# Causal linear attention followed by a top-2 mixture-of-experts feed-forward layer

A Trainium2 kernel in Tile, and a series of changes to it. Each change is traced through the code, then its result is given.

The four sequences of 2048 rows are cut into 16 blocks of 512 rows, and each slot of the main loop interleaves up to three generators: `stage_a` (layer norm and projections), `stage_b` (chunked causal attention with a running state in PSUM) and `stage_c` (output projection and routing). `stage_c` scatters each row by GpSimd DMA into per-expert regions of the DRAM tiles `rows`, and `plan` turns the counts into tiles of 256 rows for one expert. `slot_tiles` fetches those rows and the expert's weights on SP, computes the feed-forward product and stores it to `ys`; `combine` gathers the two results of each row and adds them to the saved `x1`. Tile orders the engines by the tiles they share, SP transfers keep the code's order under `manual_schedule`, and row fetches wait explicitly on the writes listed in `writes`.

## The inputs

The reference program's inputs, by name, type and shape:

~~~text
L0_attn_x: float32 [4, 2048, 256]
L0_attn_mask: int32 [4, 512]
L0_attn_Wq: float32 [256, 256]
L0_attn_bq: float32 [256]
L0_attn_Wk: float32 [256, 256]
L0_attn_bk: float32 [256]
L0_attn_Wv: float32 [256, 256]
L0_attn_bv: float32 [256]
L0_attn_Wo: float32 [256, 256]
L0_attn_bo: float32 [256]
L0_ffn_router_w: float32 [8, 256]
L0_ffn_w1: float32 [8, 512, 256]
L0_ffn_b1: float32 [8, 512]
L0_ffn_w2: float32 [8, 256, 512]
L0_ffn_b2: float32 [8, 256]
~~~

## The kernel

This version passes the check below.

~~~python
from contextlib import ExitStack
import concourse.bass as bass
import concourse.tile as tile
from concourse import mybir
from concourse.bass import ds, ts
from concourse.masks import make_identity, make_upper_triangular
from concourse._compat import with_exitstack
F32 = mybir.dt.float32
I32 = mybir.dt.int32
U32 = mybir.dt.uint32
AF = mybir.ActivationFunctionType
ALU = mybir.AluOpType
AX = mybir.AxisListType
P = 128
HEADS = 16
HD = 16
LN_EPS = 1e-5
DEN_EPS = 1e-6
@with_exitstack
def kernel_body(
    ctx: ExitStack,
    tc: tile.TileContext,
    x: bass.AP,
    wq: bass.AP,
    wk: bass.AP,
    wv: bass.AP,
    wo: bass.AP,
    bq: bass.AP,
    bk: bass.AP,
    bv: bass.AP,
    bo: bass.AP,
    rw: bass.AP,
    w1: bass.AP,
    b1: bass.AP,
    w2: bass.AP,
    b2: bass.AP,
    out: bass.AP,
):
    nc = tc.nc
    B, S, D = x.shape
    E, _, F = w1.shape
    TB = 512
    NT = TB // P
    NCC = D // P
    NFC = F // P
    NB = S // TB
    NG = 4
    HH = HEADS // 2
    W = 32
    ST = 256
    NS = ST // P
    GROUPS = ((0, 12), (12, 16))
    ROUND_ENDS = ((4, 6, 8, 10, 12), (16,))
    group_of = {n: g for g, (lo, hi) in enumerate(GROUPS) for n in range(lo, hi)}
    ROUNDS = []
    for (lo, hi), ends in zip(GROUPS, ROUND_ENDS):
        taken, counts = 0, []
        for n in ends:
            rows_in = 2 * (n - lo) * TB
            upto = max(0, -(-(rows_in - E * (ST - 1)) // ST))
            if n == hi:
                upto = (rows_in + E * (ST - 1)) // ST
            counts.append(upto - taken)
            taken = upto
        ROUNDS.append(counts)
    CAP = [(hi - lo) * TB for lo, hi in GROUPS]
    CAP = [c + ST for c in CAP]
    SPARE = [E * c for c in CAP]
    const = ctx.enter_context(tc.tile_pool(name="const", bufs=1))
    wpool = ctx.enter_context(tc.tile_pool(name="weights", bufs=1))
    att = ctx.enter_context(tc.tile_pool(name="att", bufs=1))
    grp = ctx.enter_context(tc.tile_pool(name="grp", bufs=2))
    moe = ctx.enter_context(tc.tile_pool(name="moe", bufs=2))
    small = ctx.enter_context(tc.tile_pool(name="small", bufs=2))
    dram = ctx.enter_context(tc.tile_pool(name="dram", bufs=1, space=bass.MemoryType.DRAM))
    psum = ctx.enter_context(tc.tile_pool(name="psum", bufs=7, space=bass.MemoryType.PSUM))
    ps_s = ctx.enter_context(tc.tile_pool(name="ps_s", bufs=1, space=bass.MemoryType.PSUM))
    ctx.enter_context(
        tc.manual_schedule(engines={mybir.EngineType.SP})
    )
    def bank(shape, name):
        return psum.tile(shape, F32, tag="ps", name=name)
    blocks = [(b, i * TB) for b in range(B) for i in range(NB)]
    def load_x(n: int):
        b, s0 = blocks[n]
        xt = att.tile([P, NT, D], F32, tag="x", bufs=4, name=f"x_{n}")
        nc.sync.dma_start(xt, x[b, s0 : s0 + TB, :].rearrange("(t p) d -> p t d", p=P))
        return xt
    xs = {0: load_x(0)}
    def load_square(w, name):
        t = wpool.tile([P, NCC, D], F32, tag=name, name=name)
        nc.sync.dma_start(t, w.rearrange("(cc p) o -> p cc o", p=P))
        return t
    wk_sb = load_square(wk, "wk_sb")
    wq_sb = load_square(wq, "wq_sb")
    wv_sb = load_square(wv, "wv_sb")
    wo_sb = load_square(wo, "wo_sb")
    bq_sb = const.tile([P, NCC], F32, tag="bq", name="bq_sb")
    nc.scalar.dma_start(bq_sb, bq)
    bk_sb = const.tile([P, NCC], F32, tag="bk", name="bk_sb")
    nc.scalar.dma_start(bk_sb, bk)
    bv_bc = const.tile([P, D], F32, tag="bv", name="bv_bc")
    nc.scalar.dma_start(bv_bc, bv.partition_broadcast(P))
    bo_bc = const.tile([P, D], F32, tag="bo", name="bo_bc")
    nc.scalar.dma_start(bo_bc, bo.partition_broadcast(P))
    rw_sb = const.tile([P, NCC, W], F32, tag="rw", name="rw_sb")
    nc.vector.memset(rw_sb, 0.0)
    nc.scalar.dma_start(rw_sb[:, :, 0:E], rw.rearrange("(cc p) e -> p cc e", p=P))
    b1_sb = const.tile([P, E * NFC], F32, tag="b1", name="b1_sb")
    nc.scalar.dma_start(b1_sb, b1)
    ident = const.tile([P, P], F32, tag="ident", name="ident")
    make_identity(nc, ident)
    causal = const.tile([P, P], F32, tag="causal", name="causal")
    make_upper_triangular(nc, causal)
    ones = const.tile([P, P], F32, tag="ones", name="ones")
    nc.vector.memset(ones, 1.0)
    before = const.tile([P, P], F32, tag="before", name="before")
    nc.vector.tensor_tensor(before, causal, ident, ALU.subtract)
    own = const.tile([P, HH, HD], F32, tag="own", name="own")
    nc.gpsimd.memset(own, 1.0)
    nc.gpsimd.affine_select(
        out=own, in_=own, compare_op=ALU.is_ge, fill=0.0, base=0,
        pattern=[[-HD, HH], [0, HD]], channel_multiplier=1,
    )
    nc.gpsimd.affine_select(
        out=own, in_=own, compare_op=ALU.is_ge, fill=0.0, base=HD - 1,
        pattern=[[HD, HH], [0, HD]], channel_multiplier=-1,
    )
    heads = const.tile([P, NCC, W], F32, tag="heads", name="heads")
    nc.vector.memset(heads, 0.0)
    for m in range(NCC):
        nc.vector.tensor_copy(heads[:, m, m * HH : (m + 1) * HH], own[:, :, 0])
    spread = const.tile([P, NCC, HH, HD], F32, tag="spread", name="spread")
    nc.gpsimd.memset(spread, 0.0)
    for t in range(NT):
        nc.gpsimd.affine_select(
            out=spread, in_=spread, compare_op=ALU.not_equal, fill=1.0, base=-W * t,
            pattern=[[-HH, NCC], [-1, HH], [0, HD]], channel_multiplier=1,
        )
    parity = const.tile([P, 2], F32, tag="parity", name="parity")
    for par in range(2):
        nc.vector.tensor_reduce(parity[:, par : par + 1], own[:, par::2, 0], AX.X, ALU.add)
    prio = const.tile([P, E], F32, tag="prio", name="prio")
    for e in range(E):
        nc.vector.memset(prio[:, e : e + 1], float(E - e))
    NK = max(max(max(r) for r in ROUNDS), max(CAP) // ST + 1) + 1
    count = const.tile([P, NK], F32, tag="count", name="count")
    nc.gpsimd.iota(
        count, pattern=[[1, NK]], base=0, channel_multiplier=0,
        allow_small_or_imprecise_dtypes=True,
    )
    eps_sb = const.tile([P, 1], F32, tag="eps", name="eps_sb")
    nc.vector.memset(eps_sb, LN_EPS)
    vpads = []
    for i in range(2):
        vp = const.tile([P, NT, HH, 2 * W], F32, tag=f"vpad{i}", name=f"vpad_{i}")
        nc.gpsimd.memset(vp, 0.0)
        vpads.append(vp)
    state_ps = ps_s.tile([P, NCC, P], F32, tag="state", name="state_ps")
    rows = [
        dram.tile([SPARE[g] + ROUNDS[g][-1] * ST, D], F32, tag=f"rows{g}", name=f"rows_{g}")
        for g in range(len(GROUPS))
    ]
    ys = [
        dram.tile([sum(ROUNDS[g]) * ST, D], F32, tag=f"ys{g}", name=f"ys_{g}")
        for g in range(len(GROUPS))
    ]
    x1s = [
        dram.tile([P, NT, D], F32, tag=f"x1d{n}", name=f"x1d_{n}") for n in range(len(blocks))
    ]
    zero = const.tile([P, D], F32, tag="zero", name="zero")
    nc.gpsimd.memset(zero, 0.0)
    writes = {g: [] for g in range(len(GROUPS))}
    AFTER = mybir.DependencyInfo(mybir.DependencyClass.Sync, mybir.DependencyReason.DATA)
    def ins_of(i):
        return getattr(i, "ins", i)
    def apart(inst, key):
        tc.declare_no_dep(inst, group=key, reason="disjoint rows")
        tc.add_to_no_dep_group(key, inst)
    def after(inst, others):
        for o in others:
            tc.add_manual_dep(inst, o.name, AFTER, reason="rows written before")
    def zeros(dst):
        n = dst.shape[0] // P
        return nc.sync.dma_start(
            dst.rearrange("(a p) d -> p a d", p=P),
            zero.unsqueeze(1).to_broadcast([P, n, D]),
        )
    def clear_spare(g: int):
        i = ins_of(zeros(rows[g][SPARE[g] : SPARE[g] + ROUNDS[g][-1] * ST, :]))
        apart(i, f"rows{g}")
        writes[g].append(i)
    def transposed(src, dst, name):
        for cc in range(NCC):
            pt = bank([P, NT, P], f"pt_{name}")
            for t in range(NT):
                nc.tensor.transpose(pt[:, t, :], src[:, t, ts(cc, P)], ident)
            nc.scalar.copy(dst[:, cc, :], pt.rearrange("p t i -> p (t i)"))
    def layernorm(src, dst):
        st = small.tile([P, NT, 6], F32, tag="st", name="st")
        mv = small.tile([P, NT, 2], F32, tag="mv", name="mv")
        for t in range(NT):
            nc.vector.bn_stats(st[:, t, :], src[:, t, :])
            nc.vector.bn_aggr(mv[:, t, :], st[:, t, :])
        rstd = small.tile([P, NT], F32, tag="rstd", name="rstd")
        nc.scalar.activation(rstd, mv[:, :, 1], AF.Sqrt, bias=eps_sb)
        nc.vector.reciprocal(rstd, rstd)
        for t in range(NT):
            nc.vector.tensor_scalar(
                dst[:, t, :], src[:, t, :], mv[:, t, 0:1], rstd[:, t : t + 1],
                ALU.subtract, ALU.mult,
            )
    def elu1(ps, bias, dst):
        ex = att.tile([P, TB], F32, tag="ex", bufs=2, name="ex")
        nc.scalar.activation(ex, ps, AF.Exp, bias=bias)
        re = att.tile([P, TB], F32, tag="re", bufs=2, name="re")
        nc.scalar.activation(re, ps, AF.Relu, bias=bias)
        nc.vector.scalar_tensor_tensor(dst, ex, 1.0, re, ALU.min, ALU.add)
    made = {}
    zlast = [None]
    def stage_a(n: int):
        b, s0 = blocks[n]
        xt = xs.pop(n)
        if n + 1 < len(blocks):
            xs[n + 1] = load_x(n + 1)
        xn = att.tile([P, NT, D], F32, tag="xn", name=f"xn_{n}")
        layernorm(xt, xn)
        nc.gpsimd.tensor_tensor(
            xt, xt, bo_bc.unsqueeze(1).to_broadcast([P, NT, D]), ALU.add
        )
        yield
        xnT = att.tile([P, NCC, TB], F32, tag="xnT", name=f"xnT_{n}")
        transposed(xn, xnT, "xn")
        yield
        qT = att.tile([P, NCC, TB], F32, tag="qT", name=f"qT_{n}")
        kT = att.tile([P, NCC, TB], F32, tag="kT", bufs=2, name=f"kT_{n}")
        for w, bias, dst in ((wk_sb, bk_sb, kT), (wq_sb, bq_sb, qT)):
            for m in range(NCC):
                pp = bank([P, TB], "pp")
                for cc in range(NCC):
                    nc.tensor.matmul(
                        pp, w[:, cc, ts(m, P)], xnT[:, cc, :],
                        start=(cc == 0), stop=(cc == NCC - 1),
                    )
                elu1(pp, bias[:, m : m + 1], dst[:, m, :])
            yield
        z = att.tile([P, NCC, TB], F32, tag="z", name=f"z_{n}")
        carry = small.tile([P, NCC], F32, tag="carry", name=f"carry_{n}")
        for m in range(NCC):
            nc.vector.tensor_tensor_scan(
                z[:, m, :], kT[:, m, :], kT[:, m, :],
                0.0 if s0 == 0 else zlast[0][:, m : m + 1], ALU.add, ALU.bypass,
            )
        nc.vector.tensor_copy(carry, z[:, :, TB - 1])
        zlast[0] = carry
        nc.vector.tensor_tensor(z, z, qT, ALU.mult)
        vp = vpads[n % 2]
        vp_v = vp.rearrange("p t q (s d) -> p t q s d", s=4)[:, :, :, 0::3, :]
        for t2 in range(NT // 2):
            pv = bank([P, 2, D], "pv")
            for j in range(2):
                for cc in range(NCC):
                    nc.tensor.matmul(
                        pv[:, j, :], xnT[:, cc, ts(2 * t2 + j, P)], wv_sb[:, cc, :],
                        start=(cc == 0), stop=(cc == NCC - 1),
                    )
            for j in range(2):
                nc.vector.tensor_tensor(
                    vp_v[:, 2 * t2 + j],
                    pv[:, j, :].rearrange("p (q s d) -> p q s d", s=2, d=HD),
                    bv_bc.rearrange("p (q s d) -> p q s d", s=2, d=HD),
                    ALU.add,
                )
        yield
        k_tok = att.tile([P, NT, D], F32, tag="k_tok", bufs=2, name=f"k_tok_{n}")
        for t2 in range(NT // 2):
            pk = bank([P, 2, D], "pk")
            for j in range(2):
                for m in range(NCC):
                    nc.tensor.transpose(
                        pk[:, j, ts(m, P)], kT[:, m, ts(2 * t2 + j, P)], ident
                    )
            nc.scalar.copy(k_tok[:, 2 * t2 : 2 * t2 + 2, :], pk)
        yield
        pd = bank([P, P], "pd")
        for m in range(NCC):
            for t in range(NT):
                nc.tensor.matmul(
                    pd[W * t : W * t + W, :], heads[:, m, :], z[:, m, ts(t, P)],
                    start=(m == 0), stop=(m == NCC - 1), skip_group_check=True,
                    tile_position=(0, W * t),
                )
        rden = small.tile([P, P], F32, tag="rden", name="rden")
        nc.vector.tensor_scalar_add(rden, pd, DEN_EPS)
        nc.vector.reciprocal(rden, rden)
        qs = att.tile([P, NCC, TB], F32, tag="qs", bufs=2, name=f"qs_{n}")
        prs = [bank([P, NCC, P], f"pr_{t}") for t in range(NT)]
        for m in range(NCC):
            for t in range(NT):
                part = slice(W * t, W * t + W)
                nc.tensor.matmul(
                    prs[t][:, m, :], spread[part, m], rden[part, :], start=True, stop=True,
                    tile_position=(W * t, 0),
                )
        for t in range(NT):
            nc.vector.tensor_tensor(
                qs[:, :, ts(t, P)], qT[:, :, ts(t, P)], prs[t], ALU.mult
            )
        made[n] = (xt, kT, qs, k_tok, vp, vp_v)
        yield
    summed = {}
    sstate = [None]
    def stage_b(n: int):
        b, s0 = blocks[n]
        xt, kT, qs, k_tok, vp, vp_v = made.pop(n)
        vT = att.tile([P, NCC, TB], F32, tag="vT", bufs=2, name=f"vT_{n}")
        if s0 == 0:
            st = small.tile([P, NCC, P], F32, tag="S", bufs=2, name=f"S_{n}")
            nc.vector.memset(st, 0.0)
            sstate[0] = st
        def scores(c):
            qM = att.tile([P, NCC, 2, P], F32, tag="qM", bufs=2, name="qM")
            nc.gpsimd.tensor_tensor(
                qM,
                qs[:, :, ts(c, P)].unsqueeze(2).to_broadcast([P, NCC, 2, P]),
                parity.unsqueeze(1).unsqueeze(3).to_broadcast([P, NCC, 2, P]),
                ALU.mult,
            )
            at = att.tile([P, NG, NCC, 2, P], F32, tag="at", bufs=2, name="at")
            sc = [bank([P, NCC, 2, P], f"sc_{g}") for g in range(NG)]
            for m in range(NCC):
                for g in range(NG):
                    part = slice(W * g, W * g + W)
                    nc.tensor.matmul(
                        sc[g][:, m, :, :], kT[part, m, ts(c, P)], qM[part, m, :, :],
                        start=True, stop=True,
                    )
            for g in range(NG):
                nc.vector.tensor_tensor(
                    at[:, g].rearrange("p m r i -> p (m r) i"),
                    sc[g].rearrange("p m r i -> p (m r) i"),
                    causal.unsqueeze(1).to_broadcast([P, NCC * 2, P]),
                    ALU.mult,
                )
            return at
        at = scores(0)
        yield
        for c in range(NT):
            nxt = scores(c + 1) if c + 1 < NT else None
            yield
            st = sstate[0]
            pn = bank([P, NCC, P], "pn")
            for m in range(NCC):
                nc.tensor.matmul(
                    pn[:, m, :], st[:, m, :], qs[:, m, ts(c, P)],
                    start=(m == 0), stop=False, skip_group_check=True,
                )
            for m in range(NCC):
                for par in range(2):
                    for g in range(NG):
                        nc.tensor.matmul(
                            pn[W * g : W * g + W, m, :],
                            vp[:, c, NG * m + g, W * par : W * par + W],
                            at[:, g, m, par, :],
                            start=False, stop=(par == 1), skip_group_check=True,
                            tile_position=(0, W * g),
                        )
            nc.scalar.copy(vT[:, :, ts(c, P)], pn)
            if s0 + (c + 1) * P < S:
                for m in range(NCC):
                    nc.tensor.matmul(
                        state_ps[:, m, :].rearrange("p (q s d) -> p q s d", s=2, d=HD),
                        k_tok[:, c, ts(m, P)],
                        vp_v[:, c, NG * m : NG * (m + 1)],
                        start=(s0 == 0 and c == 0 and m == 0), stop=True,
                        skip_group_check=True,
                    )
                st = small.tile([P, NCC, P], F32, tag="S", bufs=2, name=f"S_{n}_{c}")
                nc.vector.tensor_tensor(
                    st, state_ps,
                    own.rearrange("p h w -> p (h w)").unsqueeze(1).to_broadcast([P, NCC, P]),
                    ALU.mult,
                )
                sstate[0] = st
            at = nxt
            yield
        summed[n] = (xt, vT)
    ends, slotf, sels, wts, taken, bases = {}, {}, {}, {}, {}, {}
    shifts = {}
    moved = {g: [] for g in range(len(GROUPS))}
    keepone = const.tile([P, E, 2 * NT + 1], F32, tag="keepone", name="keepone")
    nc.vector.memset(keepone, 1.0)
    nc.vector.memset(keepone[:, :, 0:1], 0.0)
    def stage_c(n: int):
        g = group_of[n]
        lo, hi = GROUPS[g]
        xt, vT = summed.pop(n)
        x1 = att.tile([P, NT, D], F32, tag="x1", name=f"x1_{n}")
        for t2 in range(NT // 2):
            px = bank([P, 2, D], "px")
            for j in range(2):
                for cc in range(NCC):
                    nc.tensor.matmul(
                        px[:, j, :], vT[:, cc, ts(2 * t2 + j, P)], wo_sb[:, cc, :],
                        start=(cc == 0), stop=(cc == NCC - 1),
                    )
            pair = slice(2 * t2, 2 * t2 + 2)
            nc.vector.tensor_tensor(x1[:, pair, :], px, xt[:, pair, :], ALU.add)
        xn2 = att.tile([P, NT, D], F32, tag="xn2", bufs=2, name=f"xn2_{n}")
        layernorm(x1, xn2)
        nc.sync.dma_start(x1s[n], x1)
        yield
        xn2T = att.tile([P, NCC, TB], F32, tag="xn2T", name=f"xn2T_{n}")
        transposed(xn2, xn2T, "xn2")
        yield
        pl = bank([P, P], "pl")
        for cc in range(NCC):
            for t in range(NT):
                nc.tensor.matmul(
                    pl[W * t : W * t + W, :], rw_sb[:, cc, :], xn2T[:, cc, ts(t, P)],
                    start=(cc == 0), stop=(cc == NCC - 1), skip_group_check=True,
                    tile_position=(0, W * t),
                )
        lT = small.tile([P, P], F32, tag="lT", name="lT")
        nc.scalar.copy(lT, pl)
        plt = bank([P, NT, W], "plt")
        nc.tensor.transpose(plt.rearrange("p t w -> p (t w)"), lT, ident)
        lg = small.tile([P, NT, E], F32, tag="lg", name="lg")
        nc.vector.tensor_copy(lg, plt[:, :, 0:E])
        yield
        if n == lo:
            wts[g] = grp.tile([P, (hi - lo) * NT, 2], F32, tag="wt", name=f"wt_{g}")
            MG = (hi - lo) * NT * 2
            slotf[g] = grp.tile([P, MG], F32, tag="slotf", name=f"slotf_{g}")
            sels[g] = grp.tile([P, MG, E], F32, tag=f"sel{g}", bufs=1, name=f"sel_{g}")
            ends[g] = grp.tile([P, E, 2 * NT + 1], F32, tag="ends", name=f"ends_{g}")
            taken[g] = grp.tile([P, E], F32, tag="taken", name=f"taken_{g}")
            bases[g] = grp.tile([P, E], F32, tag="base", name=f"base_{g}")
            nc.vector.tensor_scalar_mul(bases[g], count[:, 0:E], float(CAP[g]))
            nc.vector.tensor_copy(ends[g][:, :, 0], bases[g])
            nc.vector.memset(taken[g], 0.0)
        tiles = slice((n - lo) * NT, (n - lo + 1) * NT)
        mine = slice((n - lo) * NT * 2, (n - lo + 1) * NT * 2)
        sel = sels[g][:, mine, :].rearrange("p (t k) e -> p t k e", k=2)
        def wide(v):
            return v.unsqueeze(2).to_broadcast([P, NT, E])
        prio_b = prio.unsqueeze(1).to_broadcast([P, NT, E])
        tops = []
        for r in range(2):
            top = small.tile([P, NT], F32, tag=f"top{r}", name="top")
            nc.vector.tensor_reduce(top, lg, AX.X, ALU.max)
            eq = small.tile([P, NT, E], F32, tag=f"eq{r}", name="eq")
            nc.vector.tensor_tensor(eq, lg, wide(top), ALU.is_equal)
            nc.vector.tensor_tensor(eq, eq, prio_b, ALU.mult)
            first = small.tile([P, NT], F32, tag=f"first{r}", name="first")
            nc.vector.tensor_reduce(first, eq, AX.X, ALU.max)
            nc.vector.tensor_tensor(sel[:, :, r, :], eq, wide(first), ALU.is_equal)
            if r == 0:
                nc.vector.scalar_tensor_tensor(
                    lg, sel[:, :, 0, :], -3.0e38, lg, ALU.mult, ALU.add
                )
            tops.append(top)
        sel_f = sel.rearrange("p t k e -> p (t k e)")
        M = 2 * NT
        pc = bank([P, 2, M, E], "pc")
        nc.tensor.matmul(
            pc[:, 0].rearrange("p m e -> p (m e)"), before, sel_f, start=True, stop=True
        )
        nc.tensor.matmul(
            pc[:, 1].rearrange("p m e -> p (m e)"), ones, sel_f, start=True, stop=True
        )
        nc.vector.tensor_copy(
            ends[g][:, :, 1 : M + 1].rearrange("p e m -> p m e"), pc[:, 1]
        )
        upto = small.tile([P, E, M + 1], F32, tag="upto", name="upto")
        nc.vector.tensor_tensor_scan(
            upto.rearrange("p e m -> p (e m)"), keepone.rearrange("p e m -> p (e m)"),
            ends[g].rearrange("p e m -> p (e m)"), 0.0, ALU.mult, ALU.add,
        )
        at_slot = small.tile([P, M, E], F32, tag="at_slot", name="at_slot")
        nc.vector.tensor_tensor(
            at_slot, pc[:, 0], upto[:, :, 0:M].rearrange("p e m -> p m e"), ALU.add
        )
        nc.vector.tensor_tensor(
            at_slot, at_slot, sel.rearrange("p t k e -> p (t k) e"), ALU.mult
        )
        slot_f = slotf[g][:, mine]
        nc.vector.tensor_reduce(slot_f, at_slot, AX.X, ALU.add)
        slots = small.tile([P, M], U32, tag="slots", name="slots")
        nc.vector.tensor_copy(slots, slot_f)
        nc.vector.tensor_copy(ends[g][:, :, 0], upto[:, :, M])
        for t in range(NT):
            for k in range(2):
                s = ins_of(nc.gpsimd.indirect_dma_start(
                    out=rows[g][:, :],
                    out_offset=bass.IndirectOffsetOnAxis(ap=slots[:, 2 * t + k : 2 * t + k + 1], axis=0),
                    in_=xn2[:, t, :], in_offset=None,
                ))
                apart(s, f"rows{g}")
                writes[g].append(s)
        ed = small.tile([P, NT], F32, tag="ed", name="ed")
        nc.vector.tensor_tensor(ed, tops[1], tops[0], ALU.subtract)
        nc.scalar.activation(ed, ed, AF.Exp)
        p1 = wts[g][:, tiles, 0]
        den = small.tile([P, NT], F32, tag="den", name="den")
        nc.vector.tensor_scalar_add(den, ed, 1.0)
        nc.vector.reciprocal(p1, den)
        nc.vector.tensor_tensor(wts[g][:, tiles, 1], ed, p1, ALU.mult)
        yield
    def plan(g: int, r: int):
        N = ROUNDS[g][r]
        last = r == len(ROUNDS[g]) - 1
        num = small.tile([P, E], F32, tag="num", name="num")
        nc.vector.tensor_tensor(num, ends[g][:, :, 0], bases[g], ALU.subtract)
        J = CAP[g] // ST
        steps = small.tile([P, J], F32, tag="steps", name="steps")
        nc.vector.tensor_scalar(
            steps, count[:, 0:J], float(ST), 0.0 if last else float(ST - 1), ALU.mult, ALU.add
        )
        more = small.tile([P, E, J], F32, tag="more", bufs=1, name="more")
        nc.vector.tensor_tensor(
            more, num.unsqueeze(2).to_broadcast([P, E, J]),
            steps.unsqueeze(1).to_broadcast([P, E, J]), ALU.is_gt,
        )
        have = small.tile([P, E], F32, tag="have", name="have")
        nc.vector.tensor_reduce(have, more, AX.X, ALU.add)
        nc.vector.tensor_tensor(have, have, taken[g], ALU.subtract)
        cum = small.tile([P, E], F32, tag="cum", name="cum")
        nc.vector.tensor_tensor_scan(cum, have, have, 0.0, ALU.add, ALU.bypass)
        take = small.tile([P, E], F32, tag="take", name="take")
        nc.vector.tensor_tensor(take, have, cum, ALU.subtract)
        nc.vector.tensor_scalar(take, take, float(N), 0.0, ALU.add, ALU.max)
        nc.vector.tensor_tensor(take, take, have, ALU.min)
        nc.vector.tensor_tensor_scan(cum, take, take, 0.0, ALU.add, ALU.bypass)
        row0 = small.tile([P, E], F32, tag="row0", name="row0")
        nc.vector.tensor_tensor(row0, take, cum, ALU.subtract)
        nc.vector.tensor_tensor(row0, row0, taken[g], ALU.add)
        nc.vector.scalar_tensor_tensor(row0, row0, float(ST), bases[g], ALU.mult, ALU.add)
        shift = grp.tile([P, 2, E], F32, tag=f"shift{r}", name=f"shift_{g}_{r}")
        nc.vector.tensor_scalar(
            shift[:, 0, :], row0, -1.0, float(sum(ROUNDS[g][:r]) * ST), ALU.mult, ALU.add
        )
        first = grp.tile([P, E], F32, tag=f"first{r}", name=f"first_{g}_{r}")
        nc.vector.scalar_tensor_tensor(
            first, taken[g], float(ST), bases[g], ALU.mult, ALU.add
        )
        if r == 0:
            nc.vector.tensor_copy(shift[:, 1, :], shift[:, 0, :])
        else:
            nc.vector.tensor_tensor(
                shift[:, 1, :], shift[:, 0, :], shifts[g][:, 0, :], ALU.subtract
            )
        shifts[g] = shift
        moved[g].append((first, shift[:, 1, :]))
        nc.vector.tensor_tensor(taken[g], taken[g], take, ALU.add)
        cnt = count[:, 0:N]
        hot = small.tile([P, N, E], F32, tag="hot", bufs=1, name="hot")
        nc.vector.tensor_tensor(
            hot, cum.unsqueeze(1).to_broadcast([P, N, E]),
            cnt.unsqueeze(2).to_broadcast([P, N, E]), ALU.is_le,
        )
        te = small.tile([P, N], F32, tag="te", name="te")
        nc.vector.tensor_reduce(te, hot, AX.X, ALU.add)
        nc.vector.tensor_scalar_min(te, te, float(E - 1))
        nc.vector.tensor_tensor(
            hot, te.unsqueeze(2).to_broadcast([P, N, E]),
            count[:, 0:E].unsqueeze(1).to_broadcast([P, N, E]), ALU.is_equal,
        )
        prod = small.tile([P, N, E], F32, tag="prod", bufs=1, name="prod")
        nc.vector.tensor_tensor(
            prod, hot, row0.unsqueeze(1).to_broadcast([P, N, E]), ALU.mult
        )
        off = small.tile([P, N], F32, tag="off", name="off")
        nc.vector.tensor_reduce(off, prod, AX.X, ALU.add)
        if last:
            full = small.tile([P, N], F32, tag="full", name="full")
            nc.vector.tensor_tensor(
                full, cum[:, E - 1 : E].to_broadcast([P, N]), cnt, ALU.is_gt
            )
            nc.vector.tensor_scalar_add(off, off, -float(SPARE[g]))
            nc.vector.tensor_tensor(off, off, full, ALU.mult)
            nc.vector.tensor_scalar_add(off, off, float(SPARE[g]))
        nc.vector.scalar_tensor_tensor(off, cnt, float(ST), off, ALU.mult, ALU.add)
        where = grp.tile([P, 2, N], I32, tag="where", name=f"where_{g}_{r}")
        nc.vector.tensor_copy(where[:, 0, :], te)
        nc.vector.tensor_copy(where[:, 1, :], off)
        b1t = grp.tile([P, N, NFC], F32, tag="b1t", name=f"b1t_{g}_{r}")
        b1_v = b1_sb.rearrange("p (e f) -> p f e", f=NFC)
        for f in range(NFC):
            nc.vector.tensor_tensor(
                prod, hot, b1_v[:, f, :].unsqueeze(1).to_broadcast([P, N, E]), ALU.mult
            )
            nc.vector.tensor_reduce(b1t[:, :, f], prod, AX.X, ALU.add)
        if last:
            tail = grp.tile([P, E], I32, tag="tail", name=f"tail_{g}")
            nc.vector.tensor_copy(tail, ends[g][:, :, 0])
            for e in range(E):
                at_row = nc.sync.value_load(
                    tail[0:1, e : e + 1], min_val=0, max_val=SPARE[g] - ST
                )
                i = ins_of(zeros(rows[g][ds(at_row, ST), :]))
                apart(i, f"rows{g}")
                writes[g].append(i)
        return where, b1t
    def slot_tiles(todo):
        plans, state = {}, {}
        def fetch_rows(j):
            g, r, k = todo[j]
            if (g, r) not in plans:
                plans[g, r] = plan(g, r)
            where, b1t = plans[g, r]
            e = nc.sync.value_load(where[0:1, 0, k : k + 1], min_val=0, max_val=E - 1)
            row = nc.sync.value_load(
                where[0:1, 1, k : k + 1], min_val=0, max_val=rows[g].shape[0] - ST
            )
            xs_t = moe.tile([P, NS, D], F32, tag="xs", name=f"xs_{g}_{r}_{k}")
            i = ins_of(nc.sync.dma_start(
                xs_t, rows[g][ds(row, ST), :].rearrange("(a p) d -> p a d", p=P)
            ))
            tc.add_to_no_dep_group(f"rows{g}", i)
            after(i, writes[g])
            w1t = moe.tile([P, NCC, F], F32, tag="w1", name=f"w1_{g}_{r}_{k}")
            nc.sync.dma_start(
                w1t, w1[ds(e, 1), :, :].rearrange("o (cc p) f -> p (o cc) f", p=P)
            )
            state[j] = [e, xs_t, w1t, None, None, None, b1t[:, k, :]]
        def fetch_out(j):
            g, r, k = todo[j]
            e = state[j][0]
            w2t = moe.tile([P, NFC, D], F32, tag="w2", name=f"w2_{g}_{r}_{k}")
            nc.sync.dma_start(
                w2t, w2[ds(e, 1), :, :].rearrange("o (fc p) d -> p (o fc) d", p=P)
            )
            b2t = moe.tile([P, D], F32, tag="b2", name=f"b2_{g}_{r}_{k}")
            nc.sync.dma_start(b2t, b2[ds(e, 1), :].to_broadcast([P, D]))
            state[j][3:5] = w2t, b2t
        def turned(j):
            xs_t = state[j][1]
            xT = moe.tile([P, NCC, ST], F32, tag="xT", name="xT")
            pt = bank([P, NCC, NS, P], "pt_xs")
            for cc in range(NCC):
                for a in range(NS):
                    nc.tensor.transpose(pt[:, cc, a, :], xs_t[:, a, ts(cc, P)], ident)
            nc.vector.tensor_copy(
                xT.rearrange("p c s -> p (c s)"), pt.rearrange("p c a s -> p (c a s)")
            )
            state[j][1] = xT
        def hidden(j):
            xT, w1t, bias = state[j][1], state[j][2], state[j][6]
            hT = moe.tile([P, NFC, ST], F32, tag="hT", name="hT")
            for f2 in range(NFC // 2):
                ph = bank([P, 2, ST], "ph")
                for i in range(2):
                    f = 2 * f2 + i
                    for cc in range(NCC):
                        nc.tensor.matmul(
                            ph[:, i, :], w1t[:, cc, ts(f, P)], xT[:, cc, :],
                            start=(cc == 0), stop=(cc == NCC - 1),
                        )
                for i in range(2):
                    f = 2 * f2 + i
                    nc.scalar.activation(
                        hT[:, f, :], ph[:, i, :], AF.Gelu, bias=bias[:, f : f + 1]
                    )
            state[j][5] = hT
        def output(j):
            g, r, k = todo[j]
            _, _, _, w2t, b2t, hT, _ = state.pop(j)
            py = bank([P, NS, D], "py")
            for a in range(NS):
                for f in range(NFC):
                    nc.tensor.matmul(
                        py[:, a, :], hT[:, f, ts(a, P)], w2t[:, f, :],
                        start=(f == 0), stop=(f == NFC - 1),
                    )
            yt = moe.tile([P, NS, D], F32, tag="y", name=f"y_{g}_{r}_{k}")
            nc.vector.tensor_tensor(
                yt, py, b2t.unsqueeze(1).to_broadcast([P, NS, D]), ALU.add
            )
            y0 = (sum(ROUNDS[g][:r]) + k) * ST
            nc.sync.dma_start(
                ys[g][y0 : y0 + ST, :].rearrange("(a p) d -> p a d", p=P), yt
            )
        J = len(todo)
        fetch_rows(0)
        fetch_out(0)
        yield
        turned(0)
        if J > 1:
            fetch_rows(1)
        for j in range(J):
            hidden(j)
            if j + 1 < J:
                turned(j + 1)
            if j + 2 < J:
                fetch_rows(j + 2)
            yield
            if j > 0:
                output(j - 1)
            if j + 1 < J:
                fetch_out(j + 1)
            if j + 1 < J:
                yield
        output(J - 1)
    def combine(g: int):
        lo, hi = GROUPS[g]
        MG = (hi - lo) * NT * 2
        yrow = grp.tile([P, MG], F32, tag="yrow", bufs=1, name=f"yrow_{g}")
        for r, (first, shift) in enumerate(moved[g]):
            part = moe.tile([P, NT, D], F32, tag="x1l", bufs=1, name="part")
            part = part.rearrange("p t d -> p (t d)")[:, 0 : MG * E].rearrange(
                "p (m e) -> p m e", e=E
            )
            by = grp.tile([P, MG], F32, tag="by", bufs=1, name="by")
            nc.vector.tensor_tensor(
                part, sels[g], shift.unsqueeze(1).to_broadcast([P, MG, E]), ALU.mult
            )
            nc.vector.tensor_reduce(yrow if r == 0 else by, part, AX.X, ALU.add)
            if r == 0:
                nc.vector.tensor_tensor(yrow, yrow, slotf[g], ALU.add)
                continue
            nc.vector.tensor_tensor(
                part, sels[g], first.unsqueeze(1).to_broadcast([P, MG, E]), ALU.mult
            )
            start = grp.tile([P, MG], F32, tag="start", bufs=1, name="start")
            nc.vector.tensor_reduce(start, part, AX.X, ALU.add)
            nc.vector.tensor_tensor(start, slotf[g], start, ALU.is_ge)
            nc.vector.tensor_tensor(by, by, start, ALU.mult)
            nc.vector.tensor_tensor(yrow, yrow, by, ALU.add)
        yslots = grp.tile([P, (hi - lo) * NT, 2], U32, tag="yslot", bufs=1, name=f"yslot_{g}")
        nc.vector.tensor_copy(yslots.rearrange("p t k -> p (t k)"), yrow)
        def begin(n):
            x1 = moe.tile([P, NT, D], F32, tag="x1l", bufs=1, name=f"x1l_{n}")
            nc.sync.dma_start(x1, x1s[n])
            gots = []
            for t in range(NT):
                got = moe.tile([P, 2, D], F32, tag="got", bufs=3, name=f"got_{n}_{t}")
                for k in range(2):
                    nc.gpsimd.indirect_dma_start(
                        out=got[:, k, :], out_offset=None, in_=ys[g][:, :],
                        in_offset=bass.IndirectOffsetOnAxis(
                            ap=yslots[:, (n - lo) * NT + t, k : k + 1], axis=0
                        ),
                    )
                gots.append(got)
            return x1, gots
        def end(n, x1, gots):
            b, s0 = blocks[n]
            for t in range(NT):
                for k in range(2):
                    nc.vector.scalar_tensor_tensor(
                        x1[:, t, :], gots[t][:, k, :],
                        wts[g][:, (n - lo) * NT + t, k : k + 1], x1[:, t, :],
                        ALU.mult, ALU.add,
                    )
            nc.sync.dma_start(
                out[b, s0 : s0 + TB, :].rearrange("(t p) d -> p t d", p=P), x1
            )
        for n in range(lo, hi):
            got = begin(n)
            end(n, *got)
            yield
    tiles_of = {
        (g, r): [(g, r, k) for k in range(c)]
        for g, counts in enumerate(ROUNDS)
        for r, c in enumerate(counts)
    }
    begins = {}
    for g, hs in enumerate(ROUND_ENDS):
        for r, n in enumerate(hs):
            begins[n - 1] = (g, r)
    HOLD = 5
    class Work:
        def __init__(self, todo):
            self.todo = todo
            self.it = slot_tiles(todo)
            self.steps = 0
        def step(self, n=1):
            for _ in range(n):
                if next(self.it, "end") == "end":
                    return False
                self.steps += 1
            return True
    todo0 = [t for r in range(len(ROUNDS[0])) for t in tiles_of[0, r]]
    todo1 = [t for r in range(len(ROUNDS[1])) for t in tiles_of[1, r]]
    todo = todo0 + todo1
    work = Work(todo)
    open_tiles = 0
    NBLK = len(blocks)
    done0 = None
    clear_spare(0)
    clear_spare(1)
    per_slot = [0] * (NBLK + 2)
    for s in range(NBLK + 2):
        gens = []
        if s < NBLK:
            gens.append(stage_a(s))
        if 0 <= s - 1 < NBLK:
            gens.append(stage_b(s - 1))
        if s - 2 >= 0:
            gens.append(stage_c(s - 2))
        limit = 2 * (open_tiles - 3)
        left = max(0, limit - work.steps)
        share = min(left, 9)
        if s == NBLK + 1:
            share = min(left, max(0, limit - 2 * HOLD - work.steps))
        ran = 0
        order = 20
        i = 0
        while gens:
            for it in list(gens):
                if next(it, "end") == "end":
                    gens.remove(it)
                i += 1
                while ran < share and ran * order < i * share:
                    work.step()
                    ran += 1
        while ran < share:
            work.step()
            ran += 1
        if s - 2 in begins:
            g, r = begins[s - 2]
            open_tiles += ROUNDS[g][r]
    n0 = 2 * len(todo0) + 2
    while work.steps < n0:
        work.step()
    done0 = combine(0)
    i = 0
    while work.step():
        i += 1
        if i % 3 == 0:
            next(done0, None)
    for _ in done0:
        pass
    for _ in combine(1):
        pass
_OUTS = [((4, 2048, 256), 'float32')]
def kernel(**inputs):
    import numpy as _np
    import concourse.bacc as _bacc
    import concourse.tile as _tile
    from concourse import mybir as _mybir
    from concourse.bass_utils import run_bass_kernel_spmd as _run
    g = {k: _np.asarray(v) for k, v in inputs.items()}
    host = {
        'x': g['L0_attn_x'],
        'wq': g['L0_attn_Wq'],
        'wk': g['L0_attn_Wk'],
        'wv': g['L0_attn_Wv'],
        'wo': g['L0_attn_Wo'],
        'bq': g['L0_attn_bq'].reshape(-1, 128).T,
        'bk': g['L0_attn_bk'].reshape(-1, 128).T,
        'bv': g['L0_attn_bv'],
        'bo': g['L0_attn_bo'],
        'rw': g['L0_ffn_router_w'].T,
        'w1': g['L0_ffn_w1'].transpose(0, 2, 1),
        'b1': g['L0_ffn_b1'].reshape(-1, 128).T,
        'w2': g['L0_ffn_w2'].transpose(0, 2, 1),
        'b2': g['L0_ffn_b2'],
    }
    nc = _bacc.Bacc("TRN2", target_bir_lowering=False, num_devices=1)
    arrays, args = {}, []
    for name, a in host.items():
        a = _np.ascontiguousarray(a)
        arrays[f"in_{name}_dram"] = a
        args.append(nc.dram_tensor(f"in_{name}_dram", a.shape, _mybir.dt.from_np(a.dtype), kind="ExternalInput").ap())
    for i, (shape, dtype) in enumerate(_OUTS):
        dt = _mybir.dt.from_np(_np.dtype(dtype))
        args.append(nc.dram_tensor(f"out_{i}_dram", shape, dt, kind="ExternalOutput").ap())
    with _tile.TileContext(nc) as tc:
        kernel_body(tc, *args)
    r = _run(nc, [arrays], core_ids=[0])
    got = tuple(r.results[0][f"out_{i}_dram"] for i in range(len(_OUTS)))
    return got[0]
~~~

## The check

Each version is built for the chip and then run in the instruction-level simulator with its race detector on. The run must end, and the outputs must be finite and agree with the reference within bounds. A version can fail by a data race (a PSUM bank conflict among them), a semaphore race, a deadlock, NaN or inf, wrong values, a read of memory that it has not written, or a refusal by the build. The simulator fills memory that was never written with NaN and refuses most reads of bytes that still belong to an earlier tile. Tile gives a tile its slot at its first write; tiles of one tag take their slots in the order in which the code first writes them, while other ready work may be reordered; a deadlock over slots is found when the kernel is built.

## Change 1, to the kernel above

~~~diff
--- before.py
+++ after.py
@@ -253,7 +253,7 @@
             )
         nc.vector.tensor_copy(carry, z[:, :, TB - 1])
         zlast[0] = carry
-        nc.vector.tensor_tensor(z, z, qT, ALU.mult)
+        nc.gpsimd.tensor_tensor(z, z, qT, ALU.mult)
         vp = vpads[n % 2]
         vp_v = vp.rearrange("p t q (s d) -> p t q s d", s=4)[:, :, :, 0::3, :]
         for t2 in range(NT // 2):
@@ -293,6 +293,7 @@
         rden = small.tile([P, P], F32, tag="rden", name="rden")
         nc.vector.tensor_scalar_add(rden, pd, DEN_EPS)
         nc.vector.reciprocal(rden, rden)
+        yield
         qs = att.tile([P, NCC, TB], F32, tag="qs", bufs=2, name=f"qs_{n}")
         prs = [bank([P, NCC, P], f"pr_{t}") for t in range(NT)]
         for m in range(NCC):
@@ -315,7 +316,7 @@
         xt, kT, qs, k_tok, vp, vp_v = made.pop(n)
         vT = att.tile([P, NCC, TB], F32, tag="vT", bufs=2, name=f"vT_{n}")
         if s0 == 0:
-            st = small.tile([P, NCC, P], F32, tag="S", bufs=2, name=f"S_{n}")
+            st = small.tile([P, NCC, 2, HD], F32, tag="S", bufs=2, name=f"S_{n}")
             nc.vector.memset(st, 0.0)
             sstate[0] = st
         def scores(c):
@@ -351,10 +352,13 @@
             st = sstate[0]
             pn = bank([P, NCC, P], "pn")
             for m in range(NCC):
-                nc.tensor.matmul(
-                    pn[:, m, :], st[:, m, :], qs[:, m, ts(c, P)],
-                    start=(m == 0), stop=False, skip_group_check=True,
-                )
+                for g in range(NG):
+                    part = slice(W * g, W * g + W)
+                    nc.tensor.matmul(
+                        pn[part, m, :], st[part, m], qs[part, m, ts(c, P)],
+                        start=(m == 0), stop=False, skip_group_check=True,
+                        tile_position=(W * g, W * g),
+                    )
             for m in range(NCC):
                 for par in range(2):
                     for g in range(NG):
~~~

The change moves the `z` by `qT` product to GpSimd, adds a yield in `stage_a`, reshapes the initial `S` tile and splits the state matmul into four 32-row products. Two things are to be checked: whether every tile that `sstate` holds gives `st[part, m]` as many columns as `pn[part, m, :]` has partitions, and whether `start=(m == 0)` in each quadrant of `pn` preserves the sums.

`sstate` first holds the tile made under `if s0 == 0`, now `[P, NCC, 2, HD]`, so `st[part, m]` has 2 · 16 = 32 columns against the 32 partitions of `pn[part, m, :]`. That serves c = 0 of block 0. Then `s0 + (c + 1) * P < S` reads 128 < 2048, and `st = small.tile([P, NCC, P], F32, tag="S", bufs=2, name=f"S_{n}_{c}")`, which the diff leaves alone, goes into `sstate[0]`. At c = 1 `st[part, m]` is 32 rows by 128 columns. By the Trainium skill's TensorE page a matmul computes `lhsT.T @ rhs`, so 128 output partitions are produced for a destination of 32.

`pn` takes 2 · 128 · 4 = 1024 bytes, inside one bank. The skill's PSUM page limits a clear to the bank and the quadrants written. Each m = 0 product therefore clears only its own quadrant, m = 1 finds its columns clear, and the later `start=False` products add. This place holds.

Tracing `stage_b(0)` stops at its second chunk, on the first of the four products.

Verdict: the build refuses it.

Result: the version was refused by the build.

~~~text
AssertionError: matmul output partition dimension mismatch: expected 128 (lhsT free dimension), but got 32
  line 875, in kernel: kernel_body(tc, *args)
  line 816, in kernel_body: if next(it, "end") == "end":
  line 357, in stage_b: nc.tensor.matmul(
~~~

## Change 2, to the kernel above

~~~diff
--- before.py
+++ after.py
@@ -50,7 +50,7 @@
     ST = 256
     NS = ST // P
     GROUPS = ((0, 12), (12, 16))
-    ROUND_ENDS = ((4, 6, 8, 10, 12), (16,))
+    ROUND_ENDS = ((3, 4, 6, 8, 10, 12), (16,))
     group_of = {n: g for g, (lo, hi) in enumerate(GROUPS) for n in range(lo, hi)}
     ROUNDS = []
     for (lo, hi), ends in zip(GROUPS, ROUND_ENDS):
@@ -84,7 +84,7 @@
     def load_x(n: int):
         b, s0 = blocks[n]
         xt = att.tile([P, NT, D], F32, tag="x", bufs=4, name=f"x_{n}")
-        nc.sync.dma_start(xt, x[b, s0 : s0 + TB, :].rearrange("(t p) d -> p t d", p=P))
+        nc.scalar.dma_start(xt, x[b, s0 : s0 + TB, :].rearrange("(t p) d -> p t d", p=P))
         return xt
     xs = {0: load_x(0)}
     def load_square(w, name):
~~~

The change adds a round ending after three blocks to the first group's `ROUND_ENDS` and issues the `load_x` transfers from the scalar queue instead of the sync queue. Two things are to be checked: whether each `plan` call comes after `stage_c` of every block its round counts on, and whether each `load_x` can obtain its `x` slot without a circular wait between the queues.

`begins` maps block 2 to the new round, and `open_tiles += ROUNDS[g][r]` follows the `while gens` loop of slot 4, where `stage_c(2)` was exhausted. Step 2j + 2 of `work` reaches `fetch_rows(j + 2)`. With C tiles open, `limit` is 2(C - 3), so the highest tile fetched is C - 2. A round's first tile has as index the number open before it, so its `plan` is traced only once it is open. Three blocks give `rows_in` = 3072, and ceil((3072 - 255E) / 256) full tiles exist however the rows split over E experts.

In slot s, `stage_a(s)` loads x_{s+1} while x_s, x_{s-1} and x_{s-2} hold three of four `x` slots. The fourth was x_{s-3}'s. Its last reader is `nc.vector.tensor_tensor(x1[:, pair, :], px, xt[:, pair, :], ALU.add)` in `stage_c(s - 3)`, traced in slot s - 1 from `vT` copies traced in slot s - 2. None of these needs x_{s+1}, which is first read in slot s + 1. Each wait points to earlier code, so no circle forms between the queues.

Verdict: it passes the check.

Result: the version passed the check.

## Change 3, to the kernel above

~~~diff
--- before.py
+++ after.py
@@ -753,13 +753,20 @@
                         wts[g][:, (n - lo) * NT + t, k : k + 1], x1[:, t, :],
                         ALU.mult, ALU.add,
                     )
-            nc.sync.dma_start(
+            return lambda: nc.sync.dma_start(
                 out[b, s0 : s0 + TB, :].rearrange("(t p) d -> p t d", p=P), x1
             )
+        got = begin(lo)
+        store = None
         for n in range(lo, hi):
-            got = begin(n)
-            end(n, *got)
+            nxt = begin(n + 1) if n + 1 < hi else None
+            if store is not None:
+                store()
             yield
+            store = end(n, *got)
+            got = nxt
+            yield
+        store()
     tiles_of = {
         (g, r): [(g, r, k) for k in range(c)]
         for g, counts in enumerate(ROUNDS)
@@ -801,9 +808,10 @@
             gens.append(stage_c(s - 2))
         limit = 2 * (open_tiles - 3)
         left = max(0, limit - work.steps)
-        share = min(left, 9)
+        upto = min([n + 2 for n in begins if n + 2 >= s])
         if s == NBLK + 1:
-            share = min(left, max(0, limit - 2 * HOLD - work.steps))
+            left = max(0, left - 2 * HOLD)
+        share = -(-left // (upto - s + 1))
         ran = 0
         order = 20
         i = 0
@@ -821,14 +829,14 @@
         if s - 2 in begins:
             g, r = begins[s - 2]
             open_tiles += ROUNDS[g][r]
-    n0 = 2 * len(todo0) + 2
+    n0 = 2 * len(todo0) + 3
     while work.steps < n0:
         work.step()
     done0 = combine(0)
     i = 0
     while work.step():
         i += 1
-        if i % 3 == 0:
+        if 2 * i % 3 != 1:
             next(done0, None)
     for _ in done0:
         pass
~~~

The change makes `combine` begin the next block before ending the current one, defers each output store, and re-paces the `work` steps and their interleaving with `combine(0)`. Two things are to be checked: whether every `x1l` load can get its slot given where the stores stand in SP order, and whether the new `share` keeps `plan` behind the `stage_c` calls it needs.

`x1l` has one slot, and SP is under `manual_schedule`, so its transfers keep the code's order. `got = begin(lo)` loads block 0. In the first pass `nxt = begin(n + 1) if n + 1 < hi else None` traces the load of block 1, and `end` now returns the store without issuing it. In the second pass the load of block 2 is traced before `store()`. Among these transfers SP has load 0, load 1, load 2, store 0.

Load 1 needs the slot of block 0's `x1`. That slot is freed after its last reader, store 0. Store 0 stands on SP behind load 1, so the circle is closed. GpSimd stalls with it: `end(0)` drains block 0's four `got` tiles, block 1 fills the three slots, and its fourth `got` tile waits for `end(1)`, which needs load 1.

For `share`, the divisor `upto - s + 1` is at least 1, so `share` never exceeds `left`. Inside the slot loop no step is taken beyond `2 * (open_tiles - 3)`, and `open_tiles` grows only after that slot's `stage_c`. This place holds; the wait on `x1l` decides.

Verdict: it deadlocks.

Result: the version deadlocked.

~~~text
DeadlockException: Deadlock detected!
Tile x1l_1_10975 (needed by I-10976, InstDMACopy from kernel.py::734) is waiting for a slot of tag 'x1l' of pool 'moe' (bufs=1); all of that tag's slots are held by x1l_0_10945.
Tile got_1_3_10998 (needed by I-11001, InstDMACopy from kernel.py::739) is waiting for a slot of tag 'got' of pool 'moe' (bufs=3); all of that tag's slots are held by got_1_0_10977, got_1_1_10984, got_1_2_10991.
If the tiles on a line above must be live at the same time, raise bufs= for their tag or give some of them another tag.
  line 878, in kernel: with _tile.TileContext(nc) as tc:
~~~

## Change 4, to the kernel above

~~~diff
--- before.py
+++ after.py
@@ -707,8 +707,8 @@
         MG = (hi - lo) * NT * 2
         yrow = grp.tile([P, MG], F32, tag="yrow", bufs=1, name=f"yrow_{g}")
         for r, (first, shift) in enumerate(moved[g]):
-            part = moe.tile([P, NT, D], F32, tag="x1l", bufs=1, name="part")
-            part = part.rearrange("p t d -> p (t d)")[:, 0 : MG * E].rearrange(
+            part = att.tile([P, NCC, TB], F32, tag="z", name="part")
+            part = part.rearrange("p c i -> p (c i)")[:, 0 : MG * E].rearrange(
                 "p (m e) -> p m e", e=E
             )
             by = grp.tile([P, MG], F32, tag="by", bufs=1, name="by")
@@ -730,26 +730,24 @@
         yslots = grp.tile([P, (hi - lo) * NT, 2], U32, tag="yslot", bufs=1, name=f"yslot_{g}")
         nc.vector.tensor_copy(yslots.rearrange("p t k -> p (t k)"), yrow)
         def begin(n):
-            x1 = moe.tile([P, NT, D], F32, tag="x1l", bufs=1, name=f"x1l_{n}")
+            x1 = att.tile([P, NT, D], F32, tag="x", bufs=4, name=f"x1l_{n}")
             nc.sync.dma_start(x1, x1s[n])
-            gots = []
+            got = att.tile([P, NT, 2, D], F32, tag="at", bufs=2, name=f"got_{n}")
             for t in range(NT):
-                got = moe.tile([P, 2, D], F32, tag="got", bufs=3, name=f"got_{n}_{t}")
                 for k in range(2):
                     nc.gpsimd.indirect_dma_start(
-                        out=got[:, k, :], out_offset=None, in_=ys[g][:, :],
+                        out=got[:, t, k, :], out_offset=None, in_=ys[g][:, :],
                         in_offset=bass.IndirectOffsetOnAxis(
                             ap=yslots[:, (n - lo) * NT + t, k : k + 1], axis=0
                         ),
                     )
-                gots.append(got)
-            return x1, gots
-        def end(n, x1, gots):
+            return x1, got
+        def end(n, x1, got):
             b, s0 = blocks[n]
             for t in range(NT):
                 for k in range(2):
                     nc.vector.scalar_tensor_tensor(
-                        x1[:, t, :], gots[t][:, k, :],
+                        x1[:, t, :], got[:, t, k, :],
                         wts[g][:, (n - lo) * NT + t, k : k + 1], x1[:, t, :],
                         ALU.mult, ALU.add,
                     )
~~~

The change moves the `combine` buffers from `moe` into `att`, with `part` under tag `z`, the `x1` reload under `x`, and one whole-block `got` under `at`. Two things are to be checked: whether the earlier `z`, `x` and `at` tiles are all released without waiting on `combine`, and whether the views and gathers in `part` and `got` fit those slots and write every element later read.

The last `z` reads are the `pd` matmuls of `stage_a(15)` in slot 15, the last `at` reads are the `pn` matmuls of `stage_b(15)` in slot 16, and the last `x` read is the `px` addition of `stage_c(15)` in slot 17. `combine(0)` first advances after that loop, and none of these readers takes data from it. Inside `combine`, each `part` write is followed by its `tensor_reduce`, both on Vector, before the next write. SP has load n, store n, load n + 1, so the store that frees an `x` slot precedes the load that takes it. Block n + 2 takes the `got` slot after `end(n)`, which needs its own load and gathers and the `wts` written earlier by `stage_c`.

A `z` slot has 2 · 512 = 1024 floats, as did NT · D = 4 · 256, so the view `0 : MG * E` fits as it did, and `tensor_tensor` writes all of it. `got` has 4 · 2 · 256 = 2048 floats, equal to `at` with 4 · 2 · 2 · 128. Eight gathers fill the eight `got[:, t, k, :]` that `end` reads.

Verdict: it passes the check.

Result: the version passed the check.
